# A change to a kernel

A Trainium2 kernel in raw Bass. Each change is traced through the code before it is run; then its result is given, and at the end why.

## The inputs

The reference program's inputs, by name, type and shape:

~~~text
x: float32 [6250, 256]
src: int32 [106250]
dst: int32 [106250]
L0_gnn_W1: float32 [256, 64]
L0_gnn_b1: float32 [64]
L0_gnn_W2: float32 [64, 1024]
L0_gnn_b2: float32 [1024]
L0_ffn_gate_w: float32 [256, 16]
L0_ffn_gate_b: float32 [16]
L0_ffn_w1: float32 [16, 256, 512]
L0_ffn_b1: float32 [16, 512]
L0_ffn_w2: float32 [16, 512, 256]
L0_ffn_b2: float32 [16, 256]
L0_ffn_gamma: float32 [256]
L0_ffn_beta: float32 [256]
~~~

## The kernel

This version passes the check below. Parts that the changes do not touch are left out, as marked.

~~~python
import concourse.bass as bass
from concourse import mybir
from contextlib import ExitStack
P = 128
N, C = 6250, 256
EDGES = 106250
HID = 64
E, F = 16, 512
NT = -(-N // P)
LAST = N - (NT - 1) * P
EPS = 1e-5
EC = EDGES // P
ETAIL = EDGES - EC * P
GC = 32
NCH = 832
NG = NCH // GC
PAD_INDEX = 8191
LO_BITS = 7
BLK = -(-NCH // P)
GT = 7
NGT = NT // GT
CAP = 6400
MT = 114
XROWS = E * CAP
WCOLS = 2 * C * F // P
assert MT * P >= 2 * N + E * (P - 1) and MT % 2 == 0 and N + P <= CAP
assert NG * GC == NCH and NG % 2 == 0 and NGT * GT == NT and NGT % 2 == 1
def build(nc, x, src, dst, gW1, gb1, gW2, gb2, gate_w, gate_b, w1, b1, w2, b2, gamma, beta, out):
    fp32, bf16, fp16 = mybir.dt.float32, mybir.dt.bfloat16, mybir.dt.float16
    i32, u32 = mybir.dt.int32, mybir.dt.uint32
    ALU = mybir.AluOpType
    ACT = mybir.ActivationFunctionType
    AX = mybir.AxisListType
    ds = bass.ds
    ctx = ExitStack()
    with ctx:
        def sb(name, shape, dt):
            return ctx.enter_context(nc.sbuf_tensor(name, shape, dt))
        def sem(name):
            return ctx.enter_context(nc.semaphore(name))
        lo_rows = nc.dram_tensor("lo_rows", (NCH, P), bf16, kind="Internal").ap()
        xs = nc.dram_tensor("xs", (XROWS, C), fp32, kind="Internal").ap()
        ys = nc.dram_tensor("ys", (MT * P, C), fp32, kind="Internal").ap()
        W = sb("W", [P, E * WCOLS], fp32)
        XH = sb("XH", [P, NT, C], fp32)
        RB = 14336
        R = sb("R", [P, RB // 4], fp32)
        def carve(base, start):
            at = [start]
            def take(dims, dt):
                size = {fp32: 4, i32: 4, u32: 4, bf16: 2, fp16: 2}[dt]
                n = size
                for d in dims:
                    n *= d
                n = -(-n // 4) * 4
                v = base[:, at[0] // 4:(at[0] + n) // 4]
                if dt != fp32:
                    v = v.bitcast(dt)
                at[0] += n
                if len(dims) == 2:
                    v = v.rearrange("p (a b) -> p a b", a=dims[0])
                elif len(dims) == 3:
                    v = v.rearrange("p (a b c) -> p a b c", a=dims[0], b=dims[1])
                elif len(dims) == 4:
                    v = v.rearrange("p (a b c d) -> p a b c d", a=dims[0], b=dims[1], c=dims[2])
                return v
            return take, at
        EARLY = 4
        MIDDLE = 9
        take, at = carve(W, EARLY * WCOLS * 4)
        iota_lo = take([P, GC], bf16)
        iota_hi = take([NT, GC], bf16)
# ... lines 73 to 81 left out
        take, at = carve(W, ints)
# ... lines 83 to 86 left out
        take, at = carve(R, 0)
# ... lines 88 to 103 left out
        take, at = carve(W, EARLY * WCOLS * 4)
# ... lines 105 to 107 left out
        take, at = carve(W, MIDDLE * WCOLS * 4)
# ... lines 109 to 113 left out
        take, at = carve(R, 0)
        zrows = take([C], fp32)
        coef = take([4, C], fp32)
        assert at[0] <= RB
        take, at = carve(R, 0)
        X3 = take([2, C], fp32)
        XT3 = take([2, 2, P], fp32)
        H3 = take([2, F], fp32)
        HT3 = take([2, 4, P], fp32)
        O3 = take([2, C], fp32)
        assert at[0] <= RB
        take, at = carve(W, 0)
        picks = [take([GT, 2, C], fp32) for _ in range(2)]
        xn4 = take([2, GT, C], fp32)
        acc4 = take([2, GT, C], fp32)
# ... lines 129 to 142 left out
        ident = sb("ident", [P, P], fp32)
# ... lines 144 to 151 left out
        gateb_bc = sb("gateb_bc", [P, E], fp32)
        gb1_col = sb("gb1_col", [HID, 1], fp32)
        b1T = sb("b1T", [P, E, 4], fp32)
        b2_sb = sb("b2_sb", [E, C], fp32)
        nmr = sb("nmr", [P, NT], fp32)
        rstd = sb("rstd", [P, NT], fp32)
        sd = sb("sd", [P, NT], fp32)
# ... lines 159 to 170 left out
        IDX = sb("IDX", [P, NT, 2], fp32)
        TOPV = sb("TOPV", [P, NT, 2], fp32)
        SLOT = sb("SLOT", [P, NT, 2], fp32)
        WT = sb("WT", [P, 2, NT], fp32)
# ... lines 175 to 188 left out
        tile_e = sb("tile_e", [1, P], i32)
        tile_r = sb("tile_r", [1, P], i32)
        dbase = sb("dbase", [P, E], fp32)
        GM = sb("GM", [P, NT, E], fp32)
        SLOTI = sb("SLOTI", [P, NT, 2], i32)
        PS = ctx.enter_context(nc.psum_tensor("PS", [P, 8, 512], fp32))
        def wt1(e_col, k):
            return W[:, ds(e_col + k * F, F)]
        def wt2(e_col, j):
            return W[:, ds(e_col + 2 * F + j * C, C)]
        def load_expert(eng, e, done):
            eng.dma_start(W[:, e * WCOLS:e * WCOLS + 2 * F],
                          w1[e].rearrange("(p k) f -> p (k f)", k=2)).then_inc(done, 16)
            eng.dma_start(W[:, e * WCOLS + 2 * F:(e + 1) * WCOLS],
                          w2[e].rearrange("(p j) h -> p (j h)", j=4)).then_inc(done, 16)
        weights_in = sem("weights_in")
        late_in = sem("late_in")
        experts_ready = sem("experts_ready")
        wait_mark = sem("wait_mark")
        def linker(eng, signal, start=0):
            state = [start, 0]
            def link(ins):
                state[1] += 1
                ins.then_inc(signal, 1)
                eng.wait_ge(signal, state[0] + state[1])
            def rebase(base):
                state[0], state[1] = base, 0
            link.rebase = rebase
            link.state = state
            return link
        def wait_past(eng, signal, count):
            if not isinstance(count, int) or count > 0:
                eng.wait_ge(signal, count)
        consts_set = sem("consts_set")
        pads_set = sem("pads_set")
        idx_in = sem("idx_in")
        x_loaded = sem("x_loaded")
        small_in = sem("small_in")
# ... lines 227 to 258 left out
        z_done = sem("z_done")
        z_ready = sem("z_ready")
        sig_ready = sem("sig_ready")
        S1_DEG = 0
        S1_ACC = 1
        N_CONSTS = 16
        with nc.Block() as block:
# ... lines 266 to 272 left out
                def const(ins):
                    ins.then_inc(consts_set, 1)
                    made[0] += 1
# ... lines 276 to 302 left out
            def _(sp):
                sp.wait_ge(pads_set, 3)
                for a, b in ((dst, dst_i), (src, src_i)):
                    sp.dma_start(b[:, 0:EC], a[0:EC * P].rearrange("(p c) -> p c", p=P)).then_inc(idx_in, 16)
                    sp.dma_start(b[0:ETAIL, EC:EC + 1],
                                 a[EC * P:EDGES].rearrange("(p c) -> p c", p=ETAIL)).then_inc(idx_in, 16)
                sp.dma_start(XH[:, 0:NT - 1, :],
                             x[0:(NT - 1) * P, :].rearrange("(t p) c -> p t c", p=P)).then_inc(x_loaded, 16)
                sp.dma_start(XH[0:LAST, NT - 1, :], x[(NT - 1) * P:N, :]).then_inc(x_loaded, 16)
                for e in range(EARLY):
                    load_expert(sp, e, weights_in)
                sp.wait_ge(loT_copied, 2)
                sp.dma_start(lo_rows[0:(BLK - 1) * P, :].rearrange("(b q) m -> q b m", q=P),
                             loT[:, 0:BLK - 1, :]).then_inc(lo_stored, 16)
                sp.dma_start(lo_rows[(BLK - 1) * P:NCH, :],
                             loT[0:NCH - (BLK - 1) * P, BLK - 1, :]).then_inc(lo_stored, 16)
                sp.wait_ge(lo_stored, 32)
                def load_lo(g, u):
                    sp.dma_start(lo_bc[:, u, :],
                                 lo_rows[ds(g * GC, GC), :].rearrange("c m -> (c m)").partition_broadcast(P)
                                 ).then_inc(lo_bc_in[u], 16)
                sp.wait_ge(idx_split, 4)
                load_lo(0, 0)
                load_lo(1, 1)
                with sp.Fori(1, NG // 2) as i:
                    for u in range(2):
                        sp.wait_ge(oht_ready, 2 * i + (u - 1))
                        load_lo(2 * i + u, u)
                sp.wait_ge(src_free, NG + 2)
                sp.dma_start(gW2_sb[0:HID, :], gW2).then_inc(gb2_in, 16)
                sp.dma_start(gb2_bc, gb2.partition_broadcast(P)).then_inc(gb2_in, 16)
            @block.scalar
            def _(act):
                act.dma_start(gw_sb[:, :, :], gate_w.rearrange("(p k) e -> p k e", k=2)).then_inc(small_in, 16)
                act.dma_start(gateb_bc[:, :], gate_b.partition_broadcast(P)).then_inc(small_in, 16)
                act.dma_start(gW1_sb[:, :, :], gW1.rearrange("(k p) h -> p k h", p=P)).then_inc(small_in, 16)
                act.dma_start(gb1_col[:, :], gb1.rearrange("(p o) -> p o", o=1)).then_inc(small_in, 16)
                act.dma_start(b1T[:, :, :], b1.rearrange("e (p j) -> p e j", j=4)).then_inc(small_in, 16)
                act.dma_start(b2_sb[:, :], b2).then_inc(small_in, 16)
                act.wait_ge(lo_turned, 1)
                turned = PS[:, 2, :].bitcast(bf16).rearrange("p (b m) -> p b m", m=P)
# ... lines 344 to 369 left out
                act.wait_ge(th_done, 1)
                act.wait_ge(small_in, 96)
                act.activation(th[:, :], PS[0:HID, 3, 0:1], ACT.Relu, bias=gb1_col[:, :],
                               scale=1.0 / N).then_inc(th_bcast, 1)
# ... lines 374 to 378 left out
            def _(pe):
# ... lines 380 to 400 left out
                HC = GC // 2
# ... lines 402 to 411 left out
                def scatter(g, u):
                    pe.wait_ge(weighted_ready, g + 1)
                    for c in range(GC):
                        last = nc.tensor.matmul(PS[:, S1_ACC, 0:2 * NT], oh_lo[:, u, :, c],
                                                weighted[:, u, :, :, c], start=False, stop=False)
                    last.then_inc(src_free, 1)
# ... lines 418 to 429 left out
                for k in range(2):
                    for t in range(NT):
                        last = nc.tensor.matmul(PS[:, 2, k:k + 1], XH[:, t, k * P:(k + 1) * P], wts[:, t:t + 1],
                                                start=(t == 0), stop=(t == NT - 1))
                last.then_inc(v_done, 1)
                pe.wait_ge(v_copied, 1)
                pe.wait_ge(small_in, 96)
                for k in range(2):
                    last = nc.tensor.matmul(PS[0:HID, 3, 0:1], gW1_sb[:, k, :], vcol[:, k:k + 1],
                                            start=(k == 0), stop=(k == 1))
                last.then_inc(th_done, 1)
# ... lines 441 to 447 left out
            def _(dve):
# ... lines 449 to 459 left out
                def onehot(into, part, values, g, size):
                    return nc.vector.tensor_tensor(into, part[:, ds(g * GC, GC)].unsqueeze(1)
                                                   .to_broadcast([P, size, GC]), values, ALU.is_equal)
# ... lines 463 to 487 left out
                PER = 2 * 12
                def select_lo(g, u, turn):
                    dve.wait_ge(lo_bc_in[u], 16 * turn + 16)
                    nc.vector.tensor_scalar(oh_t[:, u, :], lo_bc[:, u, :], iota_p[:, :], None,
                                            ALU.is_equal).then_inc(oht_ready, 1)
# ... lines 493 to 527 left out
                HALF = NG // 4
# ... lines 529 to 544 left out
                link(nc.vector.tensor_tensor(tmpa[:, :], PS[:, S1_ACC, 0:NT], tmpa[:, :], ALU.add))
                link(nc.vector.tensor_tensor(tmpa[:, :], tmpa[:, :], dis[:, :], ALU.add))
                nc.vector.tensor_tensor(wts[:, :], tmpa[:, :], dis[:, :], ALU.mult).then_inc(node_w, 1)
                dve.wait_ge(z_done, 1)
                for q in range(2):
                    ins = nc.vector.tensor_tensor(gb2_bc[:, q * 512:(q + 1) * 512], PS[:, 4 + q, :],
                                                  gb2_bc[:, q * 512:(q + 1) * 512], ALU.add)
# ... lines 552 to 583 left out
        e_ready = sem("e_ready")
        def pairs(eng, body):
            for u in range(2):
                body(u, 0, u, False)
            with eng.Fori(1, NGT // 2) as i:
                for u in range(2):
                    body(2 * i + u, i, u, False)
            body(NGT - 1, NGT // 2, 0, True)
        with nc.Block() as block:
            @block.sync
            def _(sp):
                for e in range(EARLY, MIDDLE):
                    load_expert(sp, e, weights_in)
                def load_x(g, i, u, last):
                    sp.wait_ge(xin_free, g + 1)
                    head = (GT - 1) * P
                    rows = LAST if last else P
                    sp.dma_start(x_in[:, u, 0:GT - 1, :],
                                 x[ds(g * (GT * P), head), :].rearrange("(t p) c -> p t c", p=P)
                                 ).then_inc(xin_in[u], 16)
                    sp.dma_start(x_in[0:rows, u, GT - 1, :], x[ds(g * (GT * P) + head, rows), :]
                                 ).then_inc(xin_in[u], 16)
                pairs(sp, load_x)
                sp.wait_ge(pads_ready, 1)
                sp.wait_ge(zrows_set, 1)
                with sp.Fori(0, E // 2) as e:
                    row = sp.value_load(pad_i[0:1, ds(e, 1)], min_val=0, max_val=XROWS - P)
                    sp.dma_start(xs[ds(row, P), :], zrows).then_inc(pads_in, 16)
                for u in range(2):
                    sp.wait_ge(xn_sent[u], 16 * 2 * GT * (NGT - NGT // 2 if u == 0 else NGT // 2))
                sp.wait_ge(pads_in, 16 * E)
            @block.gpsimd
            def _(pool):
                def send(g, i, u, last):
                    pool.wait_ge(slots_ready, g + 1)
                    pool.sem_inc(wait_mark, 1)
                    for j in range(GT):
                        rows = LAST if last and j == GT - 1 else P
                        for k in range(2):
                            nc.gpsimd.indirect_dma_start(
                                out=xs[:, :], out_offset=bass.IndirectOffsetOnAxis(ap=slot_i[0:rows, u, j, k:k + 1], axis=0),
                                in_=xn[0:rows, u, j, :], in_offset=None).then_inc(xn_sent[u], 16)
                nc.gpsimd.memset(zrows, 0.0).then_inc(zrows_set, 1)
                pairs(pool, send)
            @block.scalar
            def _(act):
                def normalise(g, i, u, last):
                    act.wait_ge(var2, g + 1)
                    act.activation(sd[:, ds(g * GT, GT)], tmpa[:, ds(g * GT, GT)], ACT.Sqrt).then_inc(sd2, 1)
                    act.wait_ge(norm2, g + 1)
                    wait_past(act, xn_sent[u], (16 * 2 * GT) * i)
                    for j in range(GT):
                        row = XH[:, ds(g * GT + j, 1), :].rearrange("p o c -> p (o c)")
                        nc.scalar.activation(xn[:, u, j, :], row, ACT.Identity, bias=nmr[:, ds(g * GT + j, 1)],
                                             scale=rstd[:, ds(g * GT + j, 1)]).then_inc(xn_ready, 1)
                    wait_past(act, logits_done, g + 0)
                    for b in range(4):
                        n = 2 if b < 3 else 1
                        act.wait_ge(turned2, 4 * g + (b + 1))
                        act.activation(xnT[:, 2 * b:2 * b + n], PS[:, b, 0:n * C].rearrange("p (j k m) -> p j k m", j=n, k=2),
                                       ACT.Copy).then_inc(turned2_read, 1)
                pairs(act, normalise)
                act.wait_ge(pads_ready, 1)
                act.wait_ge(zrows_set, 1)
                with act.Fori(E // 2, E) as e:
                    row = act.value_load(pad_i[0:1, ds(e, 1)], min_val=0, max_val=XROWS - P)
                    act.dma_start(xs[ds(row, P), :], zrows).then_inc(pads_in, 16)
                act.wait_ge(d_ready, 1)
                act.activation(sd[:, :], tmpa[:, :], ACT.Exp).then_inc(e_ready, 1)
            @block.tensor
            def _(pe):
                def gate(g, i, u, last):
                    for b in range(4):
                        n = 2 if b < 3 else 1
                        pe.wait_ge(xn_ready, GT * g + (2 * b + n))
                        wait_past(pe, turned2_read, 4 * g + 0)
                        for j in range(n):
                            for k in range(2):
                                last_ins = nc.tensor.transpose(
                                    PS[:, b, j * C + k * P:j * C + (k + 1) * P],
                                    xn[:, u, 2 * b + j, :].rearrange("p (c k) -> p k c", k=2)[:, k, :], ident[:, :])
                        last_ins.then_inc(turned2, 1)
                    pe.wait_ge(turned2_read, 4 * g + 4)
                    wait_past(pe, logits_read, g + 0)
                    for j in range(GT):
                        for k in range(2):
                            last_ins = nc.tensor.matmul(PS[:, 4, j * E:(j + 1) * E], xnT[:, j, k, :], gw_sb[:, k, :],
                                                        start=(k == 0), stop=(k == 1))
                    last_ins.then_inc(logits_done, 1)
                    pe.wait_ge(counted, g + 1)
                    s = cnt_in[:, :, :].rearrange("p j e -> p (j e)")
                    nc.tensor.matmul(PS[:, 5, 0:(GT + 1) * E], upper[:, :], s, start=True, stop=False)
                    for j in range(GT):
                        o = PS[:, 5, (j + 1) * E:(GT + 1) * E].rearrange("p (j e) -> p j e", e=E)
                        last_ins = nc.tensor.matmul(o, onesb[:, :], cnt_in[:, j:j + 1, :].to_broadcast([P, GT - j, E]),
                                                    start=False, stop=(j == GT - 1))
                    last_ins.then_inc(prefixed, 1)
                pairs(pe, gate)
                pe.wait_ge(tab_ready, 1)
                nc.tensor.transpose(PS[0:1, 6, 0:P], et[:, 0:1], ident[:, :])
                nc.tensor.transpose(PS[0:1, 6, P:2 * P], et[:, 1:2], ident[:, :]).then_inc(tab_turned, 1)
            @block.vector
            def _(dve):
# ... lines 687 to 689 left out
                A_STEPS, B_STEPS = 6 + 2, 3 + 1 + 2 + 2 + 4
# ... lines 691 to 800 left out
                link(nc.vector.reciprocal(WT[:, 0, :], tmpb[:, :]))
                link(nc.vector.tensor_tensor(WT[:, 1, :], WT[:, 0, :], sd[:, :], ALU.mult))
        x3_in = [sem("x3_in0"), sem("x3_in1")]
        x_turned = sem("x_turned")
        xt_copied = sem("xt_copied")
        mm1_done = sem("mm1_done")
        h_copied = sem("h_copied")
        h_turned = sem("h_turned")
        relu_act = sem("relu_act")
        relu_dve = sem("relu_dve")
        mm2_done = sem("mm2_done")
        o_copied = sem("o_copied")
        o_sent = [sem("o_sent0"), sem("o_sent1")]
        pool3 = sem("pool3")
        with nc.Block() as block:
            def odd_even(eng, body):
                body(1, 1, 0)
                body(2, 0, 1)
                with eng.Fori(1, (MT - 2) // 2) as i:
                    body(2 * i + 1, 1, i)
                    body(2 * i + 2, 0, i + 1)
            @block.sync
            def _(sp):
                def load(t, u):
                    row = sp.value_load(tile_r[0:1, ds(t, 1)], min_val=0, max_val=XROWS - P)
                    sp.dma_start(X3[:, u, :], xs[ds(row, P), :]).then_inc(x3_in[u], 16)
                def store(t, u):
                    sp.wait_ge(o_copied, t + 3)
                    sp.dma_start(ys[ds(t * P, P), :], O3[:, u, :]).then_inc(o_sent[u], 16)
                load(0, 0)
                load(1, 1)
                sp.wait_ge(x_turned, 1)
                load(2, 0)
                sp.wait_ge(x_turned, 2)
                load(3, 1)
                store(0, 0)
                with sp.Fori(1, MT // 2 - 1) as i:
                    for u in range(2):
                        sp.wait_ge(x_turned, 2 * i + (u + 1))
                        load(2 * i + (u + 2), u)
                        store(2 * i + (u - 1), 1 - u)
                store(MT - 3, 1)
                store(MT - 2, 0)
                store(MT - 1, 1)
                for u in range(2):
                    sp.wait_ge(o_sent[u], 16 * (MT // 2))
            @block.tensor
            def _(pe):
                def turn_x(t, u, half):
                    pe.wait_ge(x3_in[u], 16 * half + 16)
                    cols = X3[:, u, :].rearrange("p (c k) -> p k c", k=2)
                    for k in range(2):
                        last = nc.tensor.transpose(PS[:, u, k * P:(k + 1) * P], cols[:, k, :], ident[:, :])
                    last.then_inc(x_turned, 1)
                def up(t, u, e):
                    pe.wait_ge(xt_copied, t + 1)
                    pe.wait_ge(experts_ready, e + 1)
                    for k in range(2):
                        last = nc.tensor.matmul(PS[:, 2 + u, :], XT3[:, u, k, :], wt1(e * WCOLS, k),
                                                start=(k == 0), stop=(k == 1))
                    last.then_inc(mm1_done, 1)
                def turn_h(t, u):
                    pe.wait_ge(h_copied, t + 1)
                    cols = H3[:, u, :].rearrange("p (c j) -> p j c", j=4)
                    for j in range(4):
                        last = nc.tensor.transpose(PS[:, 4 + j // 2, (j % 2) * P:(j % 2 + 1) * P], cols[:, j, :], ident[:, :])
                    last.then_inc(h_turned, 1)
                def down(t, u, e):
                    pe.wait_ge(relu_act, t + 1)
                    pe.wait_ge(relu_dve, t + 1)
                    pe.wait_ge(o_copied, t + 1)
                    for j in range(4):
                        last = nc.tensor.matmul(PS[:, 6 + u, 0:C], HT3[:, u, j, :], wt2(e * WCOLS, j),
                                                start=(j == 0), stop=(j == 3))
                    last.then_inc(mm2_done, 1)
                def expert_of(t):
                    return pe.value_load(tile_e[0:1, t:t + 1], min_val=0, max_val=E - 1)
                pe.sem_inc(o_copied, 2)
                pe.wait_ge(weights_in, 32 * MIDDLE)
                pe.sem_inc(experts_ready, MIDDLE)
                turn_x(0, 0, 0)
                e_up = expert_of(0)
                turn_x(1, 1, 0)
                up(0, 0, e_up)
                e_next = expert_of(1)
                turn_h(0, 0)
                for t in range(1, MT):
                    u = t % 2
                    e_down, e_up = e_up, e_next
                    if t > 1:
                        pe.wait_ge(h_copied, t - 1)
                    up(t, u, e_up)
                    if t + 1 < MT:
                        pe.wait_ge(xt_copied, t)
                        turn_x(t + 1, 1 - u, (t + 1) // 2)
                    down(t - 1, 1 - u, e_down)
                    if t + 1 < MT:
                        e_next = expert_of(t + 1)
                    turn_h(t, u)
                down(MT - 1, 1, e_up)
            @block.scalar
            def _(act):
                def copy_x(t, u):
                    act.wait_ge(x_turned, t + 1)
                    act.activation(XT3[:, u], PS[:, u, 0:C].rearrange("p (k m) -> p k m", k=2), ACT.Copy
                                   ).then_inc(xt_copied, 1)
                def relu(t, u):
                    act.wait_ge(h_turned, t + 1)
                    e = act.value_load(tile_e[0:1, ds(t, 1)], min_val=0, max_val=E - 1)
                    for j in (0, 1):
                        last = act.activation(HT3[:, u, j, :], PS[:, 4 + j // 2, (j % 2) * P:(j % 2 + 1) * P], ACT.Relu,
                                              bias=b1T[:, ds(e, 1), j])
                    last.then_inc(relu_act, 1)
                copy_x(0, 0)
                copy_x(1, 1)
                relu(0, 0)
                def step(t, u, i):
                    act.wait_ge(mm1_done, t + 0)
                    copy_x(t + 1, 1 - u)
                    wait_past(act, mm2_done, t - 1)
                    relu(t, u)
                odd_even(act, step)
                act.wait_ge(mm2_done, MT - 2)
                relu(MT - 1, 1)
            @block.vector
            def _(dve):
                def copy_h(t, u):
                    dve.wait_ge(mm1_done, t + 1)
                    nc.vector.tensor_copy(H3[:, u, :], PS[:, 2 + u, :]).then_inc(h_copied, 1)
                def relu(t, u):
                    dve.wait_ge(h_turned, t + 1)
                    e = dve.value_load(tile_e[0:1, ds(t, 1)], min_val=0, max_val=E - 1)
                    for j in (2, 3):
                        last = nc.vector.tensor_scalar(HT3[:, u, j, :], PS[:, 4 + j // 2, (j % 2) * P:(j % 2 + 1) * P],
                                                       b1T[:, ds(e, 1), j], 0.0, ALU.add, ALU.max)
                    last.then_inc(relu_dve, 1)
                def copy_o(t, u, half):
                    dve.wait_ge(mm2_done, t + 1)
                    wait_past(dve, o_sent[u], 16 * half)
                    nc.vector.tensor_copy(O3[:, u, :], PS[:, 6 + u, 0:C]).then_inc(o_copied, 1)
                copy_h(0, 0)
                relu(0, 0)
                def step(t, u, i):
                    wait_past(dve, h_turned, t - 1)
                    copy_h(t, u)
                    copy_o(t - 1, 1 - u, i if u == 1 else i - 1)
                    relu(t, u)
                odd_even(dve, step)
                dve.wait_ge(h_turned, MT - 2)
                copy_h(MT - 1, 1)
                copy_o(MT - 2, 0, MT // 2 - 1)
                relu(MT - 1, 1)
                copy_o(MT - 1, 1, MT // 2 - 1)
            @block.gpsimd
            def _(pool):
                for e in range(MIDDLE, E):
                    load_expert(pool, e, late_in)
                    pool.wait_ge(late_in, 32 * (e - MIDDLE + 1))
                    pool.sem_inc(experts_ready, 1)
                link = linker(pool, pool3)
                PER = 2 * 9 + 2
                with pool.Fori(0, NGT) as g:
                    link.rebase(g * PER)
                    tiles = ds(g * GT, GT)
                    for k in range(2):
                        link(nc.gpsimd.tensor_tensor(oh[:, k], iota16[:, :].unsqueeze(1).to_broadcast([P, GT, E]),
                                                     IDX[:, tiles, k:k + 1].to_broadcast([P, GT, E]), ALU.subtract))
                        pool.sem_inc(wait_mark, 1)
                        link(nc.gpsimd.tensor_scalar(oh[:, k], oh[:, k], 0.0, None, ALU.is_equal))
                        link(nc.gpsimd.tensor_tensor(prodq[:, :, :], oh[:, k],
                                                     dbase[:, :].unsqueeze(1).to_broadcast([P, GT, E]), ALU.mult))
                        for half in (8, 4, 2, 1):
                            link(nc.gpsimd.tensor_tensor(prodq[:, :, 0:half], prodq[:, :, 0:half],
                                                         prodq[:, :, half:2 * half], ALU.add))
                        link(nc.gpsimd.tensor_tensor(SLOT[:, tiles, k:k + 1], SLOT[:, tiles, k:k + 1],
                                                     prodq[:, :, 0:1], ALU.add))
                        link(nc.gpsimd.tensor_tensor(oh[:, k], oh[:, k],
                                                     WT[:, k, tiles].unsqueeze(2).to_broadcast([P, GT, E]), ALU.mult))
                    link(nc.gpsimd.tensor_tensor(GM[:, tiles, :], oh[:, 0], oh[:, 1], ALU.add))
                    link(nc.gpsimd.tensor_copy(SLOTI[:, tiles, :], SLOT[:, tiles, :]))
                    assert link.state[1] == PER, link.state
# ... lines 982 to 1001 left out
        def base_bank(u, j):
            return 2 + (j + u) % 6
        def bank_before(u, j):
            earlier = [d for d in range(1, GT + j + 1)
                       if base_bank(u if d <= j else 1 - u, (j - d) % GT) == base_bank(u, j)]
            return earlier[0]
        with nc.Block() as block:
            @block.sync
            def _(sp):
                sp.dma_start(gamma_bc, gamma.partition_broadcast(P)).then_inc(affine_in, 16)
                sp.dma_start(beta_bc, beta.partition_broadcast(P)).then_inc(affine_in, 16)
                def store(g, i, u, last):
                    sp.wait_ge(out_ready, g + 1)
                    full = GT - 1 if last else GT
                    sp.dma_start(out[ds(g * (GT * P), full * P), :].rearrange("(t p) c -> p t c", p=P),
                                 out4[:, u, 0:full]).then_inc(out_sent[u], 16)
                    if last:
                        sp.dma_start(out[(NT - 1) * P:N, :], out4[0:LAST, u, GT - 1, :]).then_inc(out_sent[u], 16)
                pairs(sp, store)
                sp.wait_ge(out_sent[0], 16 * (NGT // 2 + 2))
                sp.wait_ge(out_sent[1], 16 * (NGT // 2))
            @block.gpsimd
            def _(pool):
                def pick(g, i, u, last):
                    wait_past(pool, picks_free, g - 1)
                    nc.gpsimd.tensor_copy(gidx[u], SLOTI[:, ds(g * GT, GT), :].rearrange("p t k -> p (t k)")
                                          ).then_inc(idx_copied, 1)
                    pool.wait_ge(idx_copied, g + 1)
                    pool.sem_inc(wait_mark, 1)
                    for j in range(GT):
                        rows = LAST if last and j == GT - 1 else P
                        for k in range(2):
                            nc.gpsimd.indirect_dma_start(
                                out=picks[u][0:rows, j, k, :], out_offset=None, in_=ys[:, :],
                                in_offset=bass.IndirectOffsetOnAxis(ap=gidx[u][0:rows, 2 * j + k:2 * j + k + 1], axis=0)
                            ).then_inc(picks_in[u], 16)
                pairs(pool, pick)
            @block.scalar
            def _(act):
                def front(g, u):
                    wait_past(act, base_done, GT * (g - 1))
                    act.activation(gm_s[:, u], GM[:, ds(g * GT, GT), :], ACT.Copy).then_inc(gm_copied, 1)
                    for j in range(GT):
                        act.activation(xn4[:, u, j, :], XH[:, ds(g * GT + j, 1), :].rearrange("p o c -> p (o c)"),
                                       ACT.Identity, bias=nmr[:, ds(g * GT + j, 1)],
                                       scale=rstd[:, ds(g * GT + j, 1)]).then_inc(xn4_ready, 1)
                    act.wait_ge(gm_turned, g + 1)
                    act.activation(gmT[0:E, u, 0:4, :], PS[0:E, 0, :].rearrange("p (j m) -> p j m", m=P), ACT.Copy
                                   ).then_inc(gmT_copied, 1)
                    act.activation(gmT[0:E, u, 4:GT, :],
                                   PS[0:E, 1, 0:(GT - 4) * P].rearrange("p (j m) -> p j m", m=P), ACT.Copy
                                   ).then_inc(gmT_copied, 1)
                def back(g, u):
                    act.wait_ge(var4, g + 1)
                    act.activation(sd4[:, u, :], ve4[:, u, :], ACT.Sqrt).then_inc(sd4_ready, 1)
                    act.wait_ge(norm4, g + 1)
                    wait_past(act, y4_free, g - 1)
                    for j in range(GT):
                        act.activation(y4[:, u, j, :], acc4[:, u, j, :], ACT.Identity, bias=nm4[:, u, j:j + 1],
                                       scale=rs4[:, u, j:j + 1]).then_inc(y4_ready, 1)
                front(0, 0)
                front(1, 1)
                back(0, 0)
                front(2, 0)
                back(1, 1)
                with act.Fori(1, NGT // 2) as i:
                    front(2 * i + 1, 1)
                    back(2 * i, 0)
                    front(2 * i + 2, 0)
                    back(2 * i + 1, 1)
                back(NGT - 1, 0)
            @block.tensor
            def _(pe):
                def base(g, i, u, last):
                    pe.wait_ge(gm_copied, g + 1)
                    wait_past(pe, gmT_copied, 2 * g)
                    for j in range(GT):
                        ins = nc.tensor.transpose(PS[0:E, j // 4, (j % 4) * P:(j % 4 + 1) * P], gm_s[:, u, j, :],
                                                  ident[:, :])
                    ins.then_inc(gm_turned, 1)
                    pe.wait_ge(gmT_copied, 2 * g + 2)
                    for j in range(GT):
                        o = PS[:, base_bank(u, j), 0:C]
                        wait_past(pe, base_read, GT * g + (j + 1 - bank_before(u, j)))
                        nc.tensor.matmul(o, gmT[0:E, u, j, :], b2_sb[:, :], start=True, stop=False)
                        pe.wait_ge(xn4_ready, GT * g + (j + 1))
                        nc.tensor.matmul(o, ident[:, :], xn4[:, u, j, :], start=False, stop=True
                                         ).then_inc(base_done, 1)
                pairs(pe, base)
            @block.vector
            def _(dve):
                dve.wait_ge(affine_in, 32)
                def gather_sum(g, u, i):
# ... lines 1095 to 1111 left out
                    dve.wait_ge(acc_step, 2 * g + 1)
                    dve.sem_inc(wait_mark, 1)
                    for j in range(GT):
                        ins = nc.vector.bn_aggr(mv4[:, u, j, :], st4[:, j, :])
# ... lines 1116 to 1118 left out
                def scales(g, u):
                    dve.wait_ge(sd4_ready, g + 1)
                    nc.vector.reciprocal(rs4[:, u, :], sd4[:, u, :]).then_inc(rs4_ready, 1)
                    dve.wait_ge(rs4_ready, g + 1)
                    nc.vector.scalar_tensor_tensor(nm4[:, u, :], mv4[:, u, :, 0], -1.0, rs4[:, u, :],
                                                   ALU.mult, ALU.mult).then_inc(norm4, 1)
# ... lines 1125 to 1148 left out
_INS = ['x', 'src', 'dst', 'L0_gnn_W1', 'L0_gnn_b1', 'L0_gnn_W2', 'L0_gnn_b2', 'L0_ffn_gate_w', 'L0_ffn_gate_b',
        'L0_ffn_w1', 'L0_ffn_b1', 'L0_ffn_w2', 'L0_ffn_b2', 'L0_ffn_gamma', 'L0_ffn_beta']
def kernel(**inputs):
# ... lines 1152 to 1157 left out
    for name in _INS:
        a = _np.ascontiguousarray(inputs[name])
        arrays[f"in_{name}"] = a
        args.append(nc.dram_tensor(f"in_{name}", a.shape, _mybir.dt.from_np(a.dtype), kind="ExternalInput").ap())
    args.append(nc.dram_tensor("out_0", (N, C), _mybir.dt.float32, kind="ExternalOutput").ap())
# ... lines 1163 to 1166 left out
~~~

## The check

Each version is built for the chip and then run in the instruction-level simulator with its race detector on. The run must end, and the outputs must be finite and agree with the reference within bounds. A version can fail by a data race, a semaphore race, a deadlock, NaN or inf, wrong values, a read of memory that it has not written, or a refusal by the build. The simulator fills memory that was never written with NaN and refuses most reads of bytes that still belong to an earlier tile.

## Change 1, to the kernel above

~~~diff
--- before.py
+++ after.py
@@ -23,6 +23,8 @@
 MT = 114
 XROWS = E * CAP
 WCOLS = 2 * C * F // P
+W2COLS = C * F // P
+W1BUFS = 4
 assert MT * P >= 2 * N + E * (P - 1) and MT % 2 == 0 and N + P <= CAP
 assert NG * GC == NCH and NG % 2 == 0 and NGT * GT == NT and NGT % 2 == 1
 def build(nc, x, src, dst, gW1, gb1, gW2, gb2, gate_w, gate_b, w1, b1, w2, b2, gamma, beta, out):
@@ -66,6 +68,7 @@
                 return v
             return take, at
         EARLY = 4
+        EARLY_W2 = EARLY * WCOLS // W2COLS
         MIDDLE = 9
         take, at = carve(W, EARLY * WCOLS * 4)
         iota_lo = take([P, GC], bf16)
@@ -118,10 +121,12 @@
         take, at = carve(R, 0)
         X3 = take([2, C], fp32)
         XT3 = take([2, 2, P], fp32)
-        H3 = take([2, F], fp32)
         HT3 = take([2, 4, P], fp32)
         O3 = take([2, C], fp32)
         assert at[0] <= RB
+        assert E * W2COLS <= MIDDLE * WCOLS and E * W2COLS + W1BUFS * 2 * F <= E * WCOLS
+        take, at = carve(W, E * W2COLS * 4)
+        W1S = take([W1BUFS, 2, F], fp32)
         take, at = carve(W, 0)
         picks = [take([GT, 2, C], fp32) for _ in range(2)]
         xn4 = take([2, GT, C], fp32)
@@ -152,6 +157,7 @@
         gateb_bc = sb("gateb_bc", [P, E], fp32)
         gb1_col = sb("gb1_col", [HID, 1], fp32)
         b1T = sb("b1T", [P, E, 4], fp32)
+        b1_rows = sb("b1_rows", [E * 4, P], fp32)
         b2_sb = sb("b2_sb", [E, C], fp32)
         nmr = sb("nmr", [P, NT], fp32)
         rstd = sb("rstd", [P, NT], fp32)
@@ -192,18 +198,12 @@
         GM = sb("GM", [P, NT, E], fp32)
         SLOTI = sb("SLOTI", [P, NT, 2], i32)
         PS = ctx.enter_context(nc.psum_tensor("PS", [P, 8, 512], fp32))
-        def wt1(e_col, k):
-            return W[:, ds(e_col + k * F, F)]
         def wt2(e_col, j):
-            return W[:, ds(e_col + 2 * F + j * C, C)]
+            return W[:, ds(e_col + j * C, C)]
         def load_expert(eng, e, done):
-            eng.dma_start(W[:, e * WCOLS:e * WCOLS + 2 * F],
-                          w1[e].rearrange("(p k) f -> p (k f)", k=2)).then_inc(done, 16)
-            eng.dma_start(W[:, e * WCOLS + 2 * F:(e + 1) * WCOLS],
-                          w2[e].rearrange("(p j) h -> p (j h)", j=4)).then_inc(done, 16)
+            eng.dma_start(W[:, e * W2COLS:(e + 1) * W2COLS].rearrange("p (j h) -> p j h", j=4),
+                          w2[e].rearrange("(j p) h -> p j h", j=4)).then_inc(done, 16)
         weights_in = sem("weights_in")
-        late_in = sem("late_in")
-        experts_ready = sem("experts_ready")
         wait_mark = sem("wait_mark")
         def linker(eng, signal, start=0):
             state = [start, 0]
@@ -259,6 +259,8 @@
         z_done = sem("z_done")
         z_ready = sem("z_ready")
         sig_ready = sem("sig_ready")
+        b1_turned = sem("b1_turned")
+        b1_copied = sem("b1_copied")
         S1_DEG = 0
         S1_ACC = 1
         N_CONSTS = 16
@@ -309,7 +311,7 @@
                 sp.dma_start(XH[:, 0:NT - 1, :],
                              x[0:(NT - 1) * P, :].rearrange("(t p) c -> p t c", p=P)).then_inc(x_loaded, 16)
                 sp.dma_start(XH[0:LAST, NT - 1, :], x[(NT - 1) * P:N, :]).then_inc(x_loaded, 16)
-                for e in range(EARLY):
+                for e in range(EARLY_W2):
                     load_expert(sp, e, weights_in)
                 sp.wait_ge(loT_copied, 2)
                 sp.dma_start(lo_rows[0:(BLK - 1) * P, :].rearrange("(b q) m -> q b m", q=P),
@@ -337,7 +339,7 @@
                 act.dma_start(gateb_bc[:, :], gate_b.partition_broadcast(P)).then_inc(small_in, 16)
                 act.dma_start(gW1_sb[:, :, :], gW1.rearrange("(k p) h -> p k h", p=P)).then_inc(small_in, 16)
                 act.dma_start(gb1_col[:, :], gb1.rearrange("(p o) -> p o", o=1)).then_inc(small_in, 16)
-                act.dma_start(b1T[:, :, :], b1.rearrange("e (p j) -> p e j", j=4)).then_inc(small_in, 16)
+                act.dma_start(b1_rows[:, :], b1.rearrange("e (j p) -> (e j) p", j=4)).then_inc(small_in, 16)
                 act.dma_start(b2_sb[:, :], b2).then_inc(small_in, 16)
                 act.wait_ge(lo_turned, 1)
                 turned = PS[:, 2, :].bitcast(bf16).rearrange("p (b m) -> p b m", m=P)
@@ -432,8 +434,9 @@
                         last = nc.tensor.matmul(PS[:, 2, k:k + 1], XH[:, t, k * P:(k + 1) * P], wts[:, t:t + 1],
                                                 start=(t == 0), stop=(t == NT - 1))
                 last.then_inc(v_done, 1)
+                pe.wait_ge(small_in, 96)
+                nc.tensor.transpose(PS[:, 7, 0:E * 4], b1_rows[:, :], ident[0:E * 4, 0:E * 4]).then_inc(b1_turned, 1)
                 pe.wait_ge(v_copied, 1)
-                pe.wait_ge(small_in, 96)
                 for k in range(2):
                     last = nc.tensor.matmul(PS[0:HID, 3, 0:1], gW1_sb[:, k, :], vcol[:, k:k + 1],
                                             start=(k == 0), stop=(k == 1))
@@ -545,6 +548,9 @@
                 link(nc.vector.tensor_tensor(tmpa[:, :], PS[:, S1_ACC, 0:NT], tmpa[:, :], ALU.add))
                 link(nc.vector.tensor_tensor(tmpa[:, :], tmpa[:, :], dis[:, :], ALU.add))
                 nc.vector.tensor_tensor(wts[:, :], tmpa[:, :], dis[:, :], ALU.mult).then_inc(node_w, 1)
+                dve.wait_ge(b1_turned, 1)
+                nc.vector.tensor_copy(b1T[:, :, :], PS[:, 7, 0:E * 4].rearrange("p (e j) -> p e j", j=4)
+                                      ).then_inc(b1_copied, 1)
                 dve.wait_ge(z_done, 1)
                 for q in range(2):
                     ins = nc.vector.tensor_tensor(gb2_bc[:, q * 512:(q + 1) * 512], PS[:, 4 + q, :],
@@ -592,7 +598,7 @@
         with nc.Block() as block:
             @block.sync
             def _(sp):
-                for e in range(EARLY, MIDDLE):
+                for e in range(EARLY_W2, E):
                     load_expert(sp, e, weights_in)
                 def load_x(g, i, u, last):
                     sp.wait_ge(xin_free, g + 1)
@@ -801,11 +807,10 @@
                 link(nc.vector.reciprocal(WT[:, 0, :], tmpb[:, :]))
                 link(nc.vector.tensor_tensor(WT[:, 1, :], WT[:, 0, :], sd[:, :], ALU.mult))
         x3_in = [sem("x3_in0"), sem("x3_in1")]
+        w1_in = [sem(f"w1_in{b}") for b in range(W1BUFS)]
         x_turned = sem("x_turned")
         xt_copied = sem("xt_copied")
         mm1_done = sem("mm1_done")
-        h_copied = sem("h_copied")
-        h_turned = sem("h_turned")
         relu_act = sem("relu_act")
         relu_dve = sem("relu_dve")
         mm2_done = sem("mm2_done")
@@ -813,150 +818,131 @@
         o_sent = [sem("o_sent0"), sem("o_sent1")]
         pool3 = sem("pool3")
         with nc.Block() as block:
-            def odd_even(eng, body):
-                body(1, 1, 0)
-                body(2, 0, 1)
-                with eng.Fori(1, (MT - 2) // 2) as i:
-                    body(2 * i + 1, 1, i)
-                    body(2 * i + 2, 0, i + 1)
             @block.sync
             def _(sp):
-                def load(t, u):
-                    row = sp.value_load(tile_r[0:1, ds(t, 1)], min_val=0, max_val=XROWS - P)
-                    sp.dma_start(X3[:, u, :], xs[ds(row, P), :]).then_inc(x3_in[u], 16)
-                def store(t, u):
-                    sp.wait_ge(o_copied, t + 3)
-                    sp.dma_start(ys[ds(t * P, P), :], O3[:, u, :]).then_inc(o_sent[u], 16)
-                load(0, 0)
-                load(1, 1)
-                sp.wait_ge(x_turned, 1)
-                load(2, 0)
-                sp.wait_ge(x_turned, 2)
-                load(3, 1)
-                store(0, 0)
-                with sp.Fori(1, MT // 2 - 1) as i:
-                    for u in range(2):
-                        sp.wait_ge(x_turned, 2 * i + (u + 1))
-                        load(2 * i + (u + 2), u)
-                        store(2 * i + (u - 1), 1 - u)
-                store(MT - 3, 1)
-                store(MT - 2, 0)
-                store(MT - 1, 1)
+                def load(t):
+                    row = sp.value_load(tile_r[0:1, t:t + 1], min_val=0, max_val=XROWS - P)
+                    sp.dma_start(X3[:, t % 2, :], xs[ds(row, P), :]).then_inc(x3_in[t % 2], 16)
+                def load_w1(t):
+                    e = sp.value_load(tile_e[0:1, t:t + 1], min_val=0, max_val=E - 1)
+                    sp.dma_start(W1S[:, t % W1BUFS].rearrange("p k f -> p (k f)"),
+                                 w1[ds(e, 1)].rearrange("o (p k) f -> p (o k f)", k=2)).then_inc(w1_in[t % W1BUFS], 16)
+                def store(t):
+                    sp.wait_ge(o_copied, t + 1)
+                    sp.dma_start(ys[t * P:(t + 1) * P, :], O3[:, t % 2, :]).then_inc(o_sent[t % 2], 16)
+                load(0)
+                load_w1(0)
+                load(1)
+                for t in range(1, W1BUFS):
+                    load_w1(t)
+                for t in range(MT):
+                    if t + 2 < MT:
+                        sp.wait_ge(x_turned, t + 1)
+                        load(t + 2)
+                    if t + W1BUFS < MT:
+                        sp.wait_ge(mm1_done, t + 1)
+                        load_w1(t + W1BUFS)
+                    if t >= 2:
+                        store(t - 2)
+                store(MT - 2)
+                store(MT - 1)
                 for u in range(2):
                     sp.wait_ge(o_sent[u], 16 * (MT // 2))
             @block.tensor
             def _(pe):
-                def turn_x(t, u, half):
-                    pe.wait_ge(x3_in[u], 16 * half + 16)
+                def turn_x(t):
+                    u = t % 2
+                    pe.wait_ge(x3_in[u], 16 * (t // 2 + 1))
+                    if t >= 2:
+                        pe.wait_ge(xt_copied, t - 1)
                     cols = X3[:, u, :].rearrange("p (c k) -> p k c", k=2)
                     for k in range(2):
                         last = nc.tensor.transpose(PS[:, u, k * P:(k + 1) * P], cols[:, k, :], ident[:, :])
                     last.then_inc(x_turned, 1)
-                def up(t, u, e):
+                def up(t):
+                    u, b = t % 2, t % W1BUFS
                     pe.wait_ge(xt_copied, t + 1)
-                    pe.wait_ge(experts_ready, e + 1)
-                    for k in range(2):
-                        last = nc.tensor.matmul(PS[:, 2 + u, :], XT3[:, u, k, :], wt1(e * WCOLS, k),
-                                                start=(k == 0), stop=(k == 1))
+                    pe.wait_ge(w1_in[b], 16 * (t // W1BUFS + 1))
+                    if t >= 2:
+                        pe.wait_ge(relu_act, t - 1)
+                        pe.wait_ge(relu_dve, t - 1)
+                    for j in range(4):
+                        for k in range(2):
+                            last = nc.tensor.matmul(PS[:, 2 + 2 * u + j // 2, (j % 2) * P:(j % 2 + 1) * P], W1S[:, b, k, j * P:(j + 1) * P],
+                                                    XT3[:, u, k, :], start=(k == 0), stop=(k == 1))
                     last.then_inc(mm1_done, 1)
-                def turn_h(t, u):
-                    pe.wait_ge(h_copied, t + 1)
-                    cols = H3[:, u, :].rearrange("p (c j) -> p j c", j=4)
-                    for j in range(4):
-                        last = nc.tensor.transpose(PS[:, 4 + j // 2, (j % 2) * P:(j % 2 + 1) * P], cols[:, j, :], ident[:, :])
-                    last.then_inc(h_turned, 1)
-                def down(t, u, e):
+                def down(t, e):
+                    u = t % 2
                     pe.wait_ge(relu_act, t + 1)
                     pe.wait_ge(relu_dve, t + 1)
-                    pe.wait_ge(o_copied, t + 1)
+                    if t >= 2:
+                        pe.wait_ge(o_copied, t - 1)
                     for j in range(4):
-                        last = nc.tensor.matmul(PS[:, 6 + u, 0:C], HT3[:, u, j, :], wt2(e * WCOLS, j),
+                        last = nc.tensor.matmul(PS[:, 6 + u, 0:C], HT3[:, u, j, :], wt2(e * W2COLS, j),
                                                 start=(j == 0), stop=(j == 3))
                     last.then_inc(mm2_done, 1)
                 def expert_of(t):
                     return pe.value_load(tile_e[0:1, t:t + 1], min_val=0, max_val=E - 1)
-                pe.sem_inc(o_copied, 2)
-                pe.wait_ge(weights_in, 32 * MIDDLE)
-                pe.sem_inc(experts_ready, MIDDLE)
-                turn_x(0, 0, 0)
-                e_up = expert_of(0)
-                turn_x(1, 1, 0)
-                up(0, 0, e_up)
-                e_next = expert_of(1)
-                turn_h(0, 0)
-                for t in range(1, MT):
-                    u = t % 2
-                    e_down, e_up = e_up, e_next
-                    if t > 1:
-                        pe.wait_ge(h_copied, t - 1)
-                    up(t, u, e_up)
+                pe.wait_ge(weights_in, 16 * E)
+                turn_x(0)
+                e_next = expert_of(0)
+                for t in range(MT):
+                    up(t)
                     if t + 1 < MT:
-                        pe.wait_ge(xt_copied, t)
-                        turn_x(t + 1, 1 - u, (t + 1) // 2)
-                    down(t - 1, 1 - u, e_down)
-                    if t + 1 < MT:
-                        e_next = expert_of(t + 1)
-                    turn_h(t, u)
-                down(MT - 1, 1, e_up)
+                        turn_x(t + 1)
+                    if t >= 1:
+                        e_down, e_next = e_next, expert_of(t)
+                        down(t - 1, e_down)
+                down(MT - 1, e_next)
             @block.scalar
             def _(act):
-                def copy_x(t, u):
+                def copy_x(t):
+                    u = t % 2
                     act.wait_ge(x_turned, t + 1)
+                    if t >= 2:
+                        act.wait_ge(mm1_done, t - 1)
                     act.activation(XT3[:, u], PS[:, u, 0:C].rearrange("p (k m) -> p k m", k=2), ACT.Copy
                                    ).then_inc(xt_copied, 1)
-                def relu(t, u):
-                    act.wait_ge(h_turned, t + 1)
-                    e = act.value_load(tile_e[0:1, ds(t, 1)], min_val=0, max_val=E - 1)
+                def relu(t, e):
+                    u = t % 2
+                    act.wait_ge(mm1_done, t + 1)
+                    if t >= 2:
+                        act.wait_ge(mm2_done, t - 1)
                     for j in (0, 1):
-                        last = act.activation(HT3[:, u, j, :], PS[:, 4 + j // 2, (j % 2) * P:(j % 2 + 1) * P], ACT.Relu,
+                        last = act.activation(HT3[:, u, j, :], PS[:, 2 + 2 * u + j // 2, (j % 2) * P:(j % 2 + 1) * P], ACT.Relu,
                                               bias=b1T[:, ds(e, 1), j])
                     last.then_inc(relu_act, 1)
-                copy_x(0, 0)
-                copy_x(1, 1)
-                relu(0, 0)
-                def step(t, u, i):
-                    act.wait_ge(mm1_done, t + 0)
-                    copy_x(t + 1, 1 - u)
-                    wait_past(act, mm2_done, t - 1)
-                    relu(t, u)
-                odd_even(act, step)
-                act.wait_ge(mm2_done, MT - 2)
-                relu(MT - 1, 1)
+                copy_x(0)
+                for t in range(MT):
+                    e = act.value_load(tile_e[0:1, t:t + 1], min_val=0, max_val=E - 1)
+                    if t + 1 < MT:
+                        copy_x(t + 1)
+                    relu(t, e)
             @block.vector
             def _(dve):
-                def copy_h(t, u):
+                def relu(t, e):
+                    u = t % 2
                     dve.wait_ge(mm1_done, t + 1)
-                    nc.vector.tensor_copy(H3[:, u, :], PS[:, 2 + u, :]).then_inc(h_copied, 1)
-                def relu(t, u):
-                    dve.wait_ge(h_turned, t + 1)
-                    e = dve.value_load(tile_e[0:1, ds(t, 1)], min_val=0, max_val=E - 1)
+                    if t >= 2:
+                        dve.wait_ge(mm2_done, t - 1)
                     for j in (2, 3):
-                        last = nc.vector.tensor_scalar(HT3[:, u, j, :], PS[:, 4 + j // 2, (j % 2) * P:(j % 2 + 1) * P],
+                        last = nc.vector.tensor_scalar(HT3[:, u, j, :], PS[:, 2 + 2 * u + j // 2, (j % 2) * P:(j % 2 + 1) * P],
                                                        b1T[:, ds(e, 1), j], 0.0, ALU.add, ALU.max)
                     last.then_inc(relu_dve, 1)
-                def copy_o(t, u, half):
+                def copy_o(t):
+                    u = t % 2
                     dve.wait_ge(mm2_done, t + 1)
-                    wait_past(dve, o_sent[u], 16 * half)
+                    if t >= 2:
+                        dve.wait_ge(o_sent[u], 16 * (t // 2))
                     nc.vector.tensor_copy(O3[:, u, :], PS[:, 6 + u, 0:C]).then_inc(o_copied, 1)
-                copy_h(0, 0)
-                relu(0, 0)
-                def step(t, u, i):
-                    wait_past(dve, h_turned, t - 1)
-                    copy_h(t, u)
-                    copy_o(t - 1, 1 - u, i if u == 1 else i - 1)
-                    relu(t, u)
-                odd_even(dve, step)
-                dve.wait_ge(h_turned, MT - 2)
-                copy_h(MT - 1, 1)
-                copy_o(MT - 2, 0, MT // 2 - 1)
-                relu(MT - 1, 1)
-                copy_o(MT - 1, 1, MT // 2 - 1)
+                for t in range(MT):
+                    e = dve.value_load(tile_e[0:1, t:t + 1], min_val=0, max_val=E - 1)
+                    relu(t, e)
+                    if t >= 1:
+                        copy_o(t - 1)
+                copy_o(MT - 1)
             @block.gpsimd
             def _(pool):
-                for e in range(MIDDLE, E):
-                    load_expert(pool, e, late_in)
-                    pool.wait_ge(late_in, 32 * (e - MIDDLE + 1))
-                    pool.sem_inc(experts_ready, 1)
                 link = linker(pool, pool3)
                 PER = 2 * 9 + 2
                 with pool.Fori(0, NGT) as g:
~~~

### Trace

1. The diff, in order.
   - Constants: `W2COLS` = 256·512/128 = 1024, `W1BUFS` = 4, `EARLY_W2` = 4·2048/1024 = 8.
   - R loses `H3`. W gains `W1S` at byte 65536. `b1_rows` [64,128] fp32 is new.
   - `wt1` goes. `wt2` and `load_expert` carry w2 alone, with rows `(j p)`. `late_in` and `experts_ready` go.
   - Block 1: SP loads eight w2 slices. ACT loads `b1_rows`. PE transposes it into bank 7, and DVE copies it to `b1T`. The `small_in` wait moves up.
   - Block 2: SP loads w2 slices 8 to 15.
   - Block 3: the loops are unrolled and w1 is streamed through `w1_in[0..3]`. `up` writes h transposed into banks 2+2u and 3+2u. `turn_h`, `copy_h`, `h_copied` and `h_turned` go. The pool no longer loads weights.

2. Space in R: X3 2048 + XT3 2048 + HT3 4096 + O3 2048 = 10240, within 14336. `b1_rows` adds 512 bytes per partition. W (131072), XH (50176) and R (14336) make 195584; many other tensors are not printed, so no total can be formed.

3. Space in W. The w2 slices fill columns 0..16383. Block 1 writes 0..8191, exactly the old four experts' columns. Block 2 writes 8192..16383, inside the old 8192..18431. Wt2's columns end before 15·1024+768+256 = 16384. `W1S` takes 16384..20479, and both asserts hold (16384 <= 18432, 20480 <= 32768).

4. Could `W1S` hit live data in block 3? Columns 18432..20479 held middle-block buffers. The old pool loaded experts 9 and up there in block 3, and columns 16384..18431 already held an expert. All of W was weights in block 3 and R was exactly full, so `oh` and `prodq` can be in neither. The picks at W base belong to the fourth block. No overlap arises.

5. Layout of the arithmetic. `turn_x` gives XT3[c,k,token] for channel 2c+k. W1S[p,k,f] holds w1 row 2p+k, by `"o (p k) f -> p (o k f)"`. `up` uses lhsT = W1S[:, b, k, jP..] and rhs = XT3[:, u, k, :], so the output is [f within j, token], f = j·128+p. `w2[e].rearrange("(j p) h -> p j h")` gives the same f. b1_rows row 4e+j, column p is b1[e, j·128+p]; its transpose has column 4e+j, which the copy reads as `(e j)`. All three agree.

6. The source view `(o k f)` merges a size-1 `o` with step 131072. Only one index of `o` exists, so the addresses are k·512+f and 1024 contiguous elements per partition. The register index is bounded by E-1. Nothing printed shows a refusal.

7. The b1 transpose. It writes PS[:, 7, 0:64] from 64 partitions with a 64x64 identity, fp32 to fp32. `pe.wait_ge(small_in, 96)` precedes it, and six DMAs still give 96. Who else uses bank 7 in block 1? The printed uses are 0 to 5; `lookup` is left out. PE has already run the v matmuls on `wts`, whose writer increments `node_w` at the end of DVE's scatter and lookup work, so earlier readers should be finished. The wait lines themselves are not printed. The identity's wait is among the omitted lines too.

8. Can DVE's new `wait_ge(b1_turned, 1)` deadlock? DVE increments `node_w` just before. PE then runs v, increments `v_done` and transposes before waiting on `v_copied`. The v copy cannot be DVE's between these lines, since `z_done` followed `node_w` directly in the old text and z comes after v. PE reaches the transpose without later DVE work. `b1T` is read two blocks later.

9. Weights: 8 + 8 DMAs of 16 make 256, and PE waits for `16 * E` = 256. The total needs every increment, so every w2 slice has landed.

10. PE accumulation. In bank 2+2u, group j=0 runs k=0,1, then j=1 starts in the other 128 columns. The Trainium skill's PSUM page says a first matmul clears bits over the whole bank but not data. The first group is already complete, so its sums stay. Groups never interleave.

11. Trips, PE against ACT.
   - t=0: `up(0)` needs xt_copied 1 and w1_in0 16; `turn_x(1)` needs x3_in1 16.
   - t=1: `up(1)` needs xt_copied 2; `turn_x(2)` needs x3_in0 32 and xt_copied 1; `down(0)` needs both relus at 1.
   - ACT: copy 0, copy 1, relu 0 (mm1_done 1), copy 2 (x_turned 3, mm1_done 1), relu 1.
   - t=2: `up(2)` needs xt_copied 3 and relus at 1. Each is already produced without this step.
   - t=50: `up` needs xt_copied 51 and relus at 49; ACT's copy 50 sits before relu 49, and DVE's relu 48 needs only up(48) and down(46).
   - t=113: no `turn_x`; `down(112)`, then `down(113)` with relus at 114.
   No cycle.

12. SP. Trip t waits x_turned t+1 and loads X3 for t+2, waits mm1_done t+1 and loads w1 for t+4, then stores t-2. At t=0: load 2, w1 4. At t=50: load 52, w1 54, store 48 on o_copied 49. DVE's `copy_o(t-1)` needs store t-3, issued in SP trip t-1, which needs x_turned t and mm1_done t; PE passed both before `down(t-1)`. At t=113: store 111, then 112 and 113. Each parity stores 57, and the closing wait is 16·57.

13. Reuse of buffers:
   - X3[u]: refilled after the transposes of t.
   - XT3[u]: `copy_x(t)` waits mm1_done t-1, so up(t-2) is complete.
   - HT3[u]: both relus wait mm2_done t-1.
   - Banks 0/1: xt_copied t-1. Banks 2..5: relu_act and relu_dve t-1. Banks 6/7: o_copied t-1.
   - O3[u]: o_sent 16·(t//2), counting stores up to t-2.
   ACT reads only bank 2+2u and DVE only bank 3+2u, so they do not share a bank.

14. Two DMAs on one semaphore? The DMA page warns that early completions of a second can fill the count. w1_in[b] for t+4 is issued after mm1_done t+1, and up(t) had waited for its full 16·(t//4+1). x3_in behaves alike through x_turned. For o_sent, store t+2 follows o_copied t+3, which follows DVE's wait for store t. Only one is outstanding per semaphore.

15. Expert values. At t=1 the tuple gives e_down = expert 0 and e_next = expert 1. At t=113 e_down = expert 112, and the last `down` uses expert 113. ACT and DVE load e for the same t as their bias. The old `sem_inc(o_copied, 2)` is gone, and store and down now count t+1 and t-1, consistent with DVE-only increments.

16. Pool. Its removed waits covered only its own weight loads. IDX, WT and dbase have no printed writer in block 3, so its `link` chain needs nothing from them.

17. Weighing: no fault is met. The riskiest new access is the w1 stream into W1S, closed by `sp.wait_ge(mm1_done, t + 1)` before refill and `pe.wait_ge(w1_in[b], 16 * (t // W1BUFS + 1))` before reading. What remains is bank 7 and `ident` in block 1 behind unprinted lines, and 512 more bytes. The forecast is a pass.

Verdict before the run: it passes the check (chance of passing: 85 in 100).

### Result

The version passed the check. It also gave the right result on a Trainium2 chip.

## Why change 1 passed

A near version failed with a data race:

~~~text
PsumBankConflict: PSUM bank conflict (core 0): Activation READ(PS) and the earlier DVE READ(PS) both use PSUM bank 2, partitions 0-31, and nothing orders them: the earlier instruction is DVE instruction #839 and engine Activation is only synchronized with DVE instructions through #837.
[cut]
~~~

From that version to this one:

~~~diff
--- before.py
+++ after.py
@@ -869,5 +869,5 @@
                     for j in range(4):
                         for k in range(2):
-                            last = nc.tensor.matmul(PS[:, 2 + u, j * P:(j + 1) * P], W1S[:, b, k, j * P:(j + 1) * P],
+                            last = nc.tensor.matmul(PS[:, 2 + 2 * u + j // 2, (j % 2) * P:(j % 2 + 1) * P], W1S[:, b, k, j * P:(j + 1) * P],
                                                     XT3[:, u, k, :], start=(k == 0), stop=(k == 1))
                     last.then_inc(mm1_done, 1)
@@ -910,5 +910,5 @@
                         act.wait_ge(mm2_done, t - 1)
                     for j in (0, 1):
-                        last = act.activation(HT3[:, u, j, :], PS[:, 2 + u, j * P:(j + 1) * P], ACT.Relu,
+                        last = act.activation(HT3[:, u, j, :], PS[:, 2 + 2 * u + j // 2, (j % 2) * P:(j % 2 + 1) * P], ACT.Relu,
                                               bias=b1T[:, ds(e, 1), j])
                     last.then_inc(relu_act, 1)
@@ -927,5 +927,5 @@
                         dve.wait_ge(mm2_done, t - 1)
                     for j in (2, 3):
-                        last = nc.vector.tensor_scalar(HT3[:, u, j, :], PS[:, 2 + u, j * P:(j + 1) * P],
+                        last = nc.vector.tensor_scalar(HT3[:, u, j, :], PS[:, 2 + 2 * u + j // 2, (j % 2) * P:(j % 2 + 1) * P],
                                                        b1T[:, ds(e, 1), j], 0.0, ALU.add, ALU.max)
                     last.then_inc(relu_dve, 1)
~~~

The riskiest point is that one `mm1_done` increment releases both `relu` readers, and nothing orders Activation against DVE between them. What keeps this right is the address `PS[:, 2 + 2 * u + j // 2, (j % 2) * P:(j % 2 + 1) * P]`. Activation takes j = 0, 1 from bank 2 or 4. DVE takes j = 2, 3 from bank 3 or 5.

The near version wrote and read `PS[:, 2 + u, j * P:(j + 1) * P]`, so all four 128-column pieces filled one bank, 2 or 3. Its message reports an Activation read and an earlier, unordered DVE read, both in bank 2, partitions 0-31. The pair is likely the two `relu` reads, since the three differing lines are exactly the write and those reads.

The rule is on the Trainium skill's PSUM page, and the message agrees: two engines on one bank and quadrant collide, reads against reads and disjoint columns included. The removed code had the same split, `4 + j // 2`.

Reuse across tiles is held by `relu_act` and `relu_dve` at t - 1 before `up(t)`. The w1 stream is held by `mm1_done` at t + 1 before a refill and by `w1_in[b]` before a read.

The trace in hindsight. Step 13 decided it: it named the split of banks between the two `relu` readers, which the near run shows to be essential. It gave this one line, and step 17 ranked the w1 stream as riskier.

Step 13 is false in "ACT reads only bank 2+2u and DVE only bank 3+2u". `copy_x` also has Activation read banks 0 and 1, and `copy_o` has DVE read banks 6 and 7. The two sets, 0, 1, 2, 4 and 3, 5, 6, 7, are still disjoint in the third block.

Steps 7 and 8 rested partly on left-out lines: earlier users of bank 7, the wait for `ident`, and who copies v. Step 2 could form no space total. The passing build and check settle these for the simulator, and the chip gave the right result.

To carry over. When a change lets Activation and DVE read one matmul result straight from PSUM after the same semaphore increment, compute the bank of every piece for each engine: disjoint columns of one bank still collide, even for two reads.
